# A change to a kernel

A Trainium2 kernel in raw Bass. Each change is traced through the code before it is run; then its result is given, and at the end why.

## The inputs

The reference program's inputs, by name, type and shape:

~~~text
L0_attn_x: float32 [4, 1024, 256]
L0_attn_Wq_down: float32 [256, 1024]
L0_attn_Wk_down: float32 [256, 1024]
L0_attn_Wv_down: float32 [256, 1024]
L0_attn_Wq_up_c: float32 [64, 8]
L0_attn_Wq_up_e: float32 [64, 8]
L0_attn_Wk_up_c: float32 [64, 8]
L0_attn_Wk_up_e: float32 [64, 8]
L0_attn_Wv_up: float32 [64, 16]
L0_attn_Wc: float32 [256, 256]
L0_ffn_router_w: float32 [8, 256]
L0_ffn_router_b: float32 [8]
L0_ffn_temperature: float32 [1]
L0_ffn_wg: float32 [8, 256, 512]
L0_ffn_wp: float32 [8, 256, 512]
L0_ffn_wo: float32 [8, 512, 256]
~~~

## The kernel

This version passes the check below. Parts that the changes do not touch are left out, as marked.

~~~python
import numpy as np
import concourse.bass as bass
from concourse import mybir
from contextlib import ExitStack
from collections import defaultdict
B, T, C, H, L, DH = 4, 1024, 256, 16, 64, 16
N = B * T
E, FF = 8, 512
NU = 16
GB = ((0, 1, 2), (3,))
GI = tuple(len(g) * T // 128 for g in GB)
HT = tuple(2 * n + E - 1 for n in GI)
HM = max(HT)
TILES = [(hf, i) for hf in range(2) for i in range(HT[hf])]
# ... lines 15 to 27 stand in the diff
    def add(self, *item):
        self.order.append(item)
    def job(self, *key):
        while self.held[self.turn % 3]:
            self.turn += 1
        k = self.turn % 3
        self.turn += 1
# ... lines 35 to 40 stand in the diff
        self.mark("act_x" if who == "A" else "dve_x", "f", *key)
class Lane:
    def __init__(self, most=1000):
        self.items, self.most = [], most
    def add(self, key, gen, weight, begin, end):
        self.items.append([key, gen, weight, begin, end, 0.0])
# ... lines 47 to 57 left out
    def finish(self, key):
        while any(it[0] == key for it in self.items):
            try:
                next(self.items[0][1])
            except StopIteration:
# ... lines 63 to 69 stand in the diff
                add("fold", i, a)
                job("fold", i, a)
                emptied("A", "fold", i, a)
# ... lines 73 to 84 left out
    def project(u):
        for ph in range(4):
# ... lines 87 to 121 stand in the diff
        yield 0.6
    def rstd(key):
        mark("rs", "rs", *key)
        add("rs0", *key)
# ... lines 126 to 143 stand in the diff
        add("el", b)
# ... lines 145 to 157 left out
        for part in "jklmnopq":
# ... lines 159 to 170 left out
    def clear_rows():
        for hf in range(2):
# ... lines 173 to 200 stand in the diff
            add("ot", u, q)
            job("ot", u, q)
            emptied("D", "ot", u, q)
# ... lines 204 to 210 left out
    U = 4608
    lanes = [Lane(1), Lane(), Lane(1), Lane(1), Lane()]
    lanes[4].add(("z", 0), clear_rows(), sum(HT), U * 1, U * 11)
    lanes[3].add(("r", 0), after(route(0)), 57, U * 13.07, U * 14.785)
    for u in range(NU):
# ... lines 216 to 222 stand in the diff
            lanes[2].add(("e", u // 4 - 1), batch_end(u // 4 - 1), 14, U * u + 1503, U * u + (2.0 if u < 12 else 0.674) * U)
    base = 0
    def spread(cols):
        for lane in lanes:
            lane.upto(base + cols)
# ... lines 228 to 233 left out
    for u in range(NU):
# ... lines 235 to 241 left out
        if u == 13:
            lanes[4].finish(("z", 0))
            lanes[2].finish(("e", 2))
        lanes[0].finish(("p", u + 2))
# ... lines 246 to 252 stand in the diff
        i0 = 8 * GB[hf][0]
# ... lines 254 to 274 left out
    early, late = rest(), combine(0, (24,))
# ... lines 276 to 325 left out
    def wait_ge(self, sem, value):
        if self.past.get(sem.name, 0) < value:
            self.past[sem.name] = value
            self.e.wait_ge(sem, value)
def program(nc, x, xT, wdT, wup_q, wup_k, wup_v, wc, cst, rope, rwT, rb, temp, wg, wp, wo, xs0, xs1, ys0, ys1, out):
    f32, f32r, bf, i32 = mybir.dt.float32, mybir.dt.float32r, mybir.dt.bfloat16, mybir.dt.int32
    ALU = mybir.AluOpType
    ACT = mybir.ActivationFunctionType
    AX = mybir.AxisListType.X
    NEG = -3.0e38
    xs, ys = (xs0, xs1), (ys0, ys1)
    pl_ = plan()
    order, at = pl_.order, pl_.at
    ctx = ExitStack()
    with ctx:
        def sb(name, shape, dt=f32, c=ctx):
            return c.enter_context(nc.sbuf_tensor(name, shape, dt))
# ... lines 343 to 364 stand in the diff
        lg = sb("lg", [128, 32, E])
# ... lines 366 to 376 left out
        dgm = sb("dgm", [24, 24])
# ... lines 378 to 382 left out
        WC = sb("WC", [128, 2, C + E])
# ... lines 384 to 394 stand in the diff
        ctx.enter_context(att)
# ... lines 396 to 403 left out
        XT1 = xt_("XT1")
# ... lines 405 to 418 stand in the diff
        att.close()
        W = sb("W", [128, E * WSZ])
        WH, WL = sb("WH", [128, 3, 2 * FF]), sb("WL", [128, 3, 2 * FF])
        xg, xh, xl = sb("xg", [128, 3, C]), sb("xh", [128, 2, 2, 128]), sb("xl", [128, 2, 2, 128])
# ... lines 423 to 425 left out
        def bank(*key):
            return X[:, pl_.bank[key], :]
        def claim(q, *key):
            was = pl_.before[key]
# ... lines 430 to 435 stand in the diff
            return q, kb, off, 512 - off
        def bcast_e(v, n):
            return v.unsqueeze(2).to_broadcast([128, n, E])
        def route_views(hf):
            nb, ni, i0 = len(GB[hf]), GI[hf], 8 * GB[hf][0]
            l = lg[:, i0:i0 + ni, :]
            l4 = l.rearrange("p (b i) e -> p b i e", b=nb)
            R = [r[:, 0:ni, :] for r in rt]
            Q = [r[:, 0:ni] for r in rs]
            Z = [r[:, 0:E] for r in re_]
# ... lines 446 to 452 left out
        @block.sync
# ... lines 454 to 460 stand in the diff
                    e.dma_start(UP[64 * a:64 * a + 64, i, 16 * a:16 * a + 16], w).then_inc(d_w[i], 16)
                e.dma_start(WD[i][:, :, :], wdT[i].rearrange("(j p) c -> p j c", p=128)).then_inc(d_w[i], 16)
            e.dma_start(XT[0][:, :, :], xTv[:, :, 0:T]).then_inc(d_xt[0], 16)
            e.dma_start(RP[:, :, :], rope).then_inc(d_c, 16)
            e.dma_start(WC[:, :, 0:C], wc.rearrange("(k p) n -> p k n", p=128)).then_inc(d_c, 16)
            e.dma_start(RW[:, :, :], rwT.rearrange("(k p) n -> p k n", p=128)).then_inc(d_c, 16)
            e.dma_start(RBT[:, 0:E], rb.partition_broadcast(128)).then_inc(d_c, 16)
# ... lines 468 to 488 stand in the diff
                    for sl in range(3):
                        for which, src in ((0, qo[sl]), (1, ko[sl])):
                            for h in range(2):
                                e.dma_start(KQ[s][64 * h + 16 * sl:64 * h + 16 * sl + 16, which, :, :],
                                            src[64 * which + 32 * h:64 * which + 32 * h + 32, :]).then_inc(d_kq[s], 16)
                elif kind == "mt":
# ... lines 495 to 510 stand in the diff
                    q.wait_ge(pool_init, 1)
# ... lines 512 to 532 stand in the diff
                    q.wait_ge(d_sc[hf], 32 * GI[hf])
# ... lines 534 to 541 left out
                elif kind == "co":
# ... lines 543 to 545 left out
                    else:
                        q.wait_ge(dve_co, at["co", n])
                    e.dma_start(out[n * 128:(n + 1) * 128, :], x1[:, n, :]).then_inc(d_o, 16)
            q.wait_ge(d_o, 16 * 32)
# ... lines 550 to 556 stand in the diff
                    b = claim(q, "fold", i, h)
# ... lines 558 to 588 left out
                elif kind == "pj":
                    u, ch, phase = a
# ... lines 591 to 621 stand in the diff
                    q.wait_ge(dve_mm, u + 1)
# ... lines 623 to 652 stand in the diff
                    u, h = a
                    b = claim(q, "ot", u, h)
                    q.wait_ge(act_o, 2 * u + h + 1)
                    for i in range(4):
                        t = e.transpose(b[:, i * 128:i * 128 + 128], ot[:, i * 128:i * 128 + 128], ident)
# ... lines 658 to 675 stand in the diff
                    nb, ni, i0, l, l4, R, Q, Z, Z2 = route_views(hf)
                    if step == "d":
                        b = claim(q, "r", hf, r, "d")
                        q.wait_ge(dve_z2, 3 * hf + r + 1)
                        e.transpose(b[0:nb * E, 0:128], Z2[0], ident).then_inc(pe_x, 1)
# ... lines 681 to 687 stand in the diff
                        e.matmul(b[:, 0:ni * E], ones, R[0].rearrange("p i e -> p (i e)"), start=True, stop=True).then_inc(pe_x, 1)
# ... lines 689 to 739 left out
        def _(e):
            q = Queue(e)
            e.preload_act_table_set("natural_log_exp_and_others")
            for kind, *a in order:
# ... lines 744 to 747 left out
                elif kind == "rw":
                    q.wait_ge(pe_x, at["x", "rw1"])
                    e.copy(WCT[:, :, :], bank("rw1").rearrange("p (a c) -> p a c", a=2)).then_inc(act_x, 1)
                elif kind == "pj":
# ... lines 752 to 785 stand in the diff
                    if u or h:
                        q.wait_ge(pe_x, at["x", "ot", u if h else u - 1, 1 - h])
# ... lines 788 to 799 stand in the diff
                    ve, r, tmp, nm = (lnr[i][:, 0:n] for i in range(4))
                    q.wait_ge(dve_ve, k)
                    e.activation(tmp, ve, ACT.Ln).then_inc(act_ln, 1)
                    q.wait_ge(act_ln, 2 * k - 1)
                    e.activation(r, tmp, ACT.Exp, scale=-0.5).then_inc(act_ln, 1)
                elif kind == "r":
                    hf, r, step = a
                    nb, ni, i0, l, l4, R, Q, Z, Z2 = route_views(hf)
# ... lines 808 to 856 left out
                elif kind == "co":
                    n, i = a
                    if i % 2:
                        q.wait_ge(dve_nm, 5 + (n >= 24))
                        e.activation(x1[:, n, :], x1[:, n, :], ACT.Identity, bias=lnr[3][:, i:i + 1],
                                     scale=lnr[1][:, i:i + 1]).then_inc(act_co, 1)
        @block.vector
        def _(e):
            q = Queue(e)
            chained = 0
            def link(t):
                nonlocal chained
                chained += 1
                t.then_inc(dve_c, 1)
# ... lines 871 to 881 left out
            e.memset(UP[:, :, :], 0.0).then_inc(dve_init, 1)
            e.memset(O[:, :], 0.0)
# ... lines 884 to 892 stand in the diff
                    b = bank("we", i)
                    q.wait_ge(pe_x, at["x", "we", i])
                    for ct in range(2):
                        src = b[:, ct * 256:ct * 256 + 256]
# ... lines 897 to 903 left out
                elif kind == "rw":
# ... lines 905 to 910 left out
                    e.tensor_copy(WC[:, :, C:C + E], bank("rw2")[:, 0:2 * E].rearrange("p (c e) -> p c e", c=2)).then_inc(dve_x, 1)
                    link(e.tensor_scalar(RBT[:, E:E + 1], RBT[:, E:E + 1], 0.1, None, ALU.max))
# ... lines 913 to 958 stand in the diff
                    b, g = u // 4, u % 4
                    q.wait_ge(pe_x, at["x", "ot", u, h])
                    if u or h:
                        q.wait_ge(dve_x, at["f", "ot", u if h else u - 1, 1 - h])
# ... lines 963 to 969 stand in the diff
                    b, n = a
                    z, d, p = x1[:, b * 8 + n, :], lg[:, b * 8 + n, :], n % 2
# ... lines 972 to 978 stand in the diff
                    linked()
                    link(e.bn_stats(st6[:, p, :], z))
                    linked()
                    link(e.bn_aggr(mv[:, n, :], st6[:, p, :]))
                elif kind == "rs0":
                    n = a[-1]
                    k = at["rs", *a]
                    ve = lnr[0][:, 0:n]
# ... lines 987 to 996 left out
                elif kind == "rs1":
                    n = a[-1]
                    k = at["rs", *a]
                    ve, r, tmp, nm = (lnr[i][:, 0:n] for i in range(4))
# ... lines 1001 to 1016 left out
                elif kind == "r":
                    hf, r, step = a
                    nb, ni, i0, l, l4, R, Q, Z, Z2 = route_views(hf)
# ... lines 1020 to 1171 left out
        def _(e):
# ... lines 1173 to 1176 left out
            e.iota(REV[:, :], pattern=[[-1, E]], base=E, channel_multiplier=0, allow_small_or_imprecise_dtypes=True).then_inc(pool_init, 1)
            for kind, *a in order:
                if kind == "pj":
# ... lines 1180 to 1192 stand in the diff
                    elif phase == 3:
                        q.wait_ge(act_part, at["h", u, ch])
                        e.tensor_tensor(pl[:, cs].bitcast(f32r), t1[:, ch, :], ph[:, cs], ALU.subtract).then_inc(pool_rope, 1)
                elif kind == "s":
# ... lines 1197 to 1204 stand in the diff
                    q.wait_ge(dve_nm, b + 1)
# ... lines 1206 to 1229 left out
                elif kind == "cw":
                    hf, = a
# ... lines 1232 to 1238 stand in the diff
                        q.wait_ge(dve_yg, n - 3)
# ... lines 1240 to 1244 left out
def kernel(**inputs):
    import concourse.bacc as bacc
    from concourse.bass_utils import run_bass_kernel_spmd
# ... lines 1248 to 1256 stand in the diff
    rope = np.zeros((16, 2, T), np.float32)
    rope[:8, 0] = 1.0
# ... lines 1259 to 1271 stand in the diff
    }
# ... lines 1273 to 1281 left out
~~~

## The check

Each version is built for the chip and then run in the instruction-level simulator with its race detector on. The run must end, and the outputs must be finite and agree with the reference within bounds. A version can fail by a data race, a semaphore race, a deadlock, NaN or inf, wrong values, a read of memory that it has not written, or a refusal by the build. The simulator fills memory that was never written with NaN and refuses most reads of bytes that still belong to an earlier tile. The race detector takes semaphore waits and drains, with what follows from them, as order. Queue order serves between TensorE's matmuls and transposes, except in the row-tile case below; on another engine it does not order a compute instruction's write after an earlier compute instruction's read, whatever the distance. It also counts as data races, when nothing orders them, two engines on one PSUM bank and 32-partition quadrant, reads included; two matmuls from different row tiles of one tiling mode into one bank and quadrant; and two Pool instructions in which different Q7 cores both read or both write the same 16 partitions, the cores being counted from each operand's start partition. A wait on an engine's compute instruction covers its earlier compute instructions. Most reads of SBUF or PSUM bytes last written under another tensor's name are refused, padding included.

## Change 1, to the kernel above

~~~diff
--- before.py
+++ after.py
@@ -15,13 +15,18 @@
 NT = len(TILES)
 WSZ = 2 * FF * 2 + 4 * C
 STEPS = [(q, kb) for q in range(2) for kb in range(4 * q + 4)]
-MAXES = [(p, qb, k0, min((qb + 1) * 128, k0 + 512)) for p in range(2) for qb in range(8)
-         for k0 in range(0, (qb + 1) * 128, 512)]
+ROWS = (0, 2, 4, 6, 1, 5, 3, 7)
+BANKS = (([(7, 0, 512, 0)], 28, 1), ([(7, 512, 1024, 0)], 29, 1), ([(6, 0, 512, 0)], 15, 1),
+         ([(4, 512, 640, 0), (6, 512, 896, 128)], 11, 4), ([(5, 0, 512, 0)], 23, 1),
+         ([(1, 0, 256, 0), (5, 512, 768, 256)], 18, 4), ([(4, 0, 512, 0)], 8, 1), ([(3, 0, 512, 0)], 24, 1),
+         ([(0, 0, 128, 0), (2, 0, 384, 128)], 3, 4))
+MAXES = [(p, *bank) for p in range(2) for bank in BANKS]
 EDGE = [n for n, (q, kb) in enumerate(STEPS) if kb >= 4 * q]
 class Plan:
     def __init__(self):
         self.order, self.at, self.count = [], {}, defaultdict(int)
         self.bank, self.before, self.left, self.held, self.turn = {}, {}, [None] * 3, [False] * 3, 0
+        self.score = {}
     def mark(self, sem, *key):
         self.count[sem] += 1
         self.at[key] = self.count[sem]
@@ -35,6 +40,8 @@
         self.held[k] = True
         self.bank[key], self.before[key] = k, self.left[k]
         self.mark("pe_x", "x", *key)
+    def sjob(self, *key):
+        self.score[key] = len(self.score)
     def emptied(self, who, *key):
         k = self.bank[key]
         self.held[k], self.left[k] = False, (who, *key)
@@ -63,7 +70,7 @@
                 self.items.pop(0)
 def plan():
     p = Plan()
-    add, mark, job, emptied = p.add, p.mark, p.job, p.emptied
+    add, mark, job, emptied, sjob = p.add, p.mark, p.job, p.emptied, p.sjob
     def fold():
         for i in range(3):
             for a in range(2):
@@ -87,35 +94,31 @@
             for ch in range(2):
                 add("pj", u, ch, ph)
                 if ph == 0:
-                    job("pj", u, ch)
-                    emptied("A", "pj", u, ch)
+                    sjob("pj", u, ch)
                     mark("pool_rope", "A", u, ch)
-                elif ph == 1:
-                    mark("dve_swap", "swap", u, ch)
                 elif ph == 2:
                     mark("pool_rope", "B", u, ch)
                     mark("pool_rope", "C", u, ch)
-                else:
+                elif ph == 3:
                     mark("act_part", "h", u, ch)
                     mark("pool_rope", "D", u, ch)
                 yield 1
         add("pd", u)
     def values(b):
-        for i in range(8):
+        for i in range(4):
             add("v", b, i)
-            job("v", b, i)
-            emptied("A", "v", b, i)
-            yield 0.5
+            sjob("v", b, i)
+            yield 1
     def maxima(u):
-        for n, (p, qb, k0, k1) in enumerate(MAXES):
+        for n in range(len(MAXES)):
             add("m", u, n)
             for a in range(2):
                 job("m", u, n, a)
             for a in range(2):
                 emptied("D", "m", u, n, a)
-            yield (k1 - k0) / 480 + 0.14
+            yield 1
         add("mm", u)
-        yield 1.159
+        yield 0.5
         add("mt", u)
         job("mt", u)
         emptied("D", "mt", u)
@@ -126,18 +129,22 @@
         yield 0.6
         add("rs1", *key)
     def batch_end(b):
-        for i in range(9):
-            if i < 8:
+        for i in range(5):
+            if i < 4:
                 add("et", b, i)
-                job("et", b, i)
-                emptied("A", "et", b, i)
-                yield 0.4
+                if b < B - 1:
+                    sjob("et", b, i)
+                else:
+                    job("et", b, i)
+                    emptied("A", "et", b, i)
+                yield 0.8
             if i == 0:
                 continue
-            add("ep", b, i - 1)
-            job("ep", b, i - 1)
-            emptied("D", "ep", b, i - 1)
-            yield 1.0
+            for n in (2 * i - 2, 2 * i - 1):
+                add("ep", b, n)
+                job("ep", b, n)
+                emptied("D", "ep", b, n)
+                yield 1.0
         yield from rstd(("e", b, 8))
         add("en", b)
         yield 1.5
@@ -173,28 +180,28 @@
             for h in range(HT[hf]):
                 add("z", hf, h)
                 yield 1
-    pending = []
+    pending, late = [], []
+    def values_product():
+        u, n = late.pop(0)
+        add("pv", u, n)
+        q, kb = STEPS[n]
+        if kb == 4 * q + 3:
+            add("oc", u, q)
+            pending.append((u, q))
     def attend(u, spread):
-        cols, late = 0, None
-        def pv(n):
-            add("pv", u, n)
-            q, kb = STEPS[n]
-            if kb == 4 * q + 3:
-                add("oc", u, q)
-                pending.append((u, q))
+        cols = 0
         for n, (q, kb) in enumerate(STEPS):
             w = 512 - max(0, kb * 128 - q * 512)
             for pr in range(2):
                 add("s", u, n, pr)
+                sjob("s", u, n, pr)
                 spread(cols + (0.35, 0.484)[pr] * w)
             turn_out()
-            if late is not None:
-                pv(late)
+            if len(late) == 2:
+                values_product()
             cols += w
-            late = n
+            late.append((u, n))
             spread(cols)
-        pv(late)
-        spread(4608)
     def turn_out():
         while pending:
             u, q = pending.pop(0)
@@ -216,7 +223,7 @@
         if u + 2 < NU:
             lanes[0].add(("p", u + 2), project(u + 2), 8, U * u - 1785 * (u > 0), U * u + 3214)
         if u + 1 < NU:
-            lanes[1].add(("m", u + 1), maxima(u + 1), 27, U * u - 300 * (u > 0), U * (u + 1) - 300)
+            lanes[1].add(("m", u + 1), maxima(u + 1), 19.1, U * u - 900 * (u > 0), U * (u + 1) - 900)
         if u % 4 == 2 and u // 4 + 1 < B:
             lanes[2].add(("v", u // 4 + 1), values(u // 4 + 1), 4, U * u, U * u + 4000)
         if u % 4 == 0 and u:
@@ -246,7 +253,9 @@
         lanes[1].finish(("m", u + 1))
         if u % 4 == 3:
             lanes[2].finish(("v", b + 1))
-    turn_out()
+    while late:
+        values_product()
+        turn_out()
     lanes[3].finish(("r", 0))
     add("moe")
     def combine(hf, groups):
@@ -343,22 +352,22 @@
         def sem(name):
             return ctx.enter_context(nc.semaphore(name))
         pe_x, pe_s, pe_pv, pe_up = (sem(n) for n in ("pe_x", "pe_s", "pe_pv", "pe_up"))
-        act_x, act_p, act_o, act_part, act_fn, act_ln, act_w, act_relu, act_ca, act_co, act_xh = (
-            sem("act_" + n) for n in ("x", "p", "o", "part", "fn", "ln", "w", "relu", "ca", "co", "xh"))
-        dve_x, dve_swap, dve_mm, dve_mb, dve_init, dve_we, dve_c, dve_ve, dve_nm, dve_lg, dve_fn, dve_z2, dve_mask, dve_pos, dve_wgt, dve_eid, dve_co, dve_yg, dve_wl, dve_h = (
-            sem("dve_" + n) for n in ("x", "swap", "mm", "mb", "init", "we", "c", "ve", "nm", "lg", "fn", "z2", "mask", "pos",
+        act_x, act_s, act_o, act_part, act_fn, act_ln, act_w, act_relu, act_ca, act_co, act_xh = (
+            sem("act_" + n) for n in ("x", "s", "o", "part", "fn", "ln", "w", "relu", "ca", "co", "xh"))
+        dve_x, dve_mm, dve_init, dve_we, dve_c, dve_ve, dve_nm, dve_lg, dve_fn, dve_z2, dve_mask, dve_pos, dve_wgt, dve_eid, dve_co, dve_yg, dve_wl, dve_h = (
+            sem("dve_" + n) for n in ("x", "mm", "init", "we", "c", "ve", "nm", "lg", "fn", "z2", "mask", "pos",
                                       "wgt", "eid", "co", "yg", "wl", "h"))
         pool_rope, pool_init, pool_nrm, pool_wl, pool_tri = (sem("pool_" + n) for n in ("rope", "init", "nrm", "wl", "tri"))
         d_cst, d_c, d_x, d_z, d_fw, d_o = (sem("d_" + n) for n in ("cst", "c", "x", "z", "fw", "o"))
         d_w, d_kq, d_m, d_g, d_one = ([sem(f"d_{n}{i}") for i in range(3)] for n in ("w", "kq", "m", "g", "one"))
-        d_xt, d_sc = ([sem(f"d_{n}{i}") for i in range(2)] for n in ("xt", "sc"))
+        d_xt, d_sc, d_sw = ([sem(f"d_{n}{i}") for i in range(2)] for n in ("xt", "sc", "sw"))
         d_y = [[sem(f"d_y{hf}{i}") for i in range(2)] for hf in range(2)]
         d_cb = [sem(f"d_cb{i}") for i in range(4)]
         S = [ctx.enter_context(nc.psum_tensor(f"S{i}", [128, 2, 512], f32)) for i in range(2)]
         O = ctx.enter_context(nc.psum_tensor("O", [128, 512], f32))
         X = ctx.enter_context(nc.psum_tensor("X", [128, 3, 512], f32))
-        CST = sb("CST", [128, 5, 128])
-        ident, maskd, upper, ones = (CST[:, i, :] for i in range(4))
+        CST = sb("CST", [128, 3, 128])
+        ident, upper, ones = (CST[:, i, :] for i in range(3))
         x1 = sb("x1", [128, 32, 256])
         wgt = sb("wgt", [128, 2, 32])
         posi = sb("posi", [128, 2, 32], i32)
@@ -384,11 +393,10 @@
         UP = sb("UP", [128, 3, 32])
         ot = sb("ot", [128, 512])
         rec = sb("rec", [128, 4, 4])
-        yT = sb("yT", [128, 2, 2, 128])
-        mx = sb("mx", [128, 2, 32, 2])
-        MQ = sb("MQ", [128, 512], bf)
+        yT = sb("yT", [128, 2, 2, 2, 128])
+        mx = sb("mx", [128, 2, 4, 32])
+        BM = sb("BM", [128, 4, 128], bf)
         mm_ = sb("mm", [128, 32])
-        mT = sb("mT", [32, 2, 128])
         mb = sb("mb", [32, 2, 2, 128])
         zt = sb("zt", [128, C])
         att = ExitStack()
@@ -405,14 +413,14 @@
         RP = sb("RP", [128, 2, T], c=att)
         WE = sb("WE", [128, 2, 3 * C + E], c=att)
         tr, tq, t1 = (sb(n, [128, 2, 512], c=att) for n in ("tr", "tq", "t1"))
-        ph, pl = (sb(n, [128, T], c=att) for n in ("ph", "pl"))
+        ph, pl = (n[:, :, :].rearrange("p a t -> p (a t)") for n in (tr, t1))
         with ExitStack() as before:
-            WD2 = sb("WD2", [128, 8, C], c=before)
+            WD2, BMF = sb("WD2", [128, 8, C], c=before), sb("BMF", [128, 4, 128], c=before)
         KQ2 = kq_("KQ2")
         KQ0 = kq_("KQ0")
         with ExitStack() as before:
             FT, WCT = sb("FT", [128, 3, 2, C], c=before), sb("WCT", [128, 2, C], c=before)
-        P = sb("P", [128, 2, 2, 2, 512], c=att)
+        P = sb("P", [128, 2, 3, 2, 512], c=att)
         V1 = sb("V1", [128, 8, H, 17], c=att)
         XT, V, KQ, WD = [XT0, XT1], [V0, V1], [KQ0, KQ1, KQ2], [WD0, WD1, WD2]
         yn = [yn0, yn1[:, :].rearrange("p (i c) -> p i c", i=8)]
@@ -430,6 +438,15 @@
             if was:
                 q.wait_ge(act_x if was[0] == "A" else dve_x, at["f", *was[1:]])
             return bank(*key)
+        def half(*key):
+            return S[pl_.score[key] % 2]
+        def claim_half(q, *key):
+            k = pl_.score[key]
+            if k >= 2:
+                q.wait_ge(act_s, k - 1)
+            return half(*key)
+        def scored(*key):
+            return pl_.score[key] + 1
         def width(n):
             q, kb = STEPS[n]
             off = max(0, kb * 128 - q * 512)
@@ -454,7 +471,8 @@
         def _(e):
             q = Queue(e)
             xTv = xT.rearrange("(k p) t -> p k t", p=128)
-            e.dma_start(CST[:, :, :], cst).then_inc(d_cst, 16)
+            e.dma_start(CST[:, :, :], cst[:, 0:3, :]).then_inc(d_cst, 16)
+            e.dma_start(BMF[:, :, :], cst[:, 3:7, :]).then_inc(d_cst, 16)
             q.wait_ge(dve_init, 1)
             for i, w in enumerate((wup_q, wup_k, wup_v)):
                 for a in range(2):
@@ -468,21 +486,32 @@
             e.dma_start(RBT[:, E:E + 1], temp.partition_broadcast(128)).then_inc(d_c, 16)
             e.dma_start(XT[1][:, :, :], xTv[:, :, T:2 * T]).then_inc(d_xt[1], 16)
             e.dma_start(x1[:, :, :], x.rearrange("(i p) c -> p i c", p=128)).then_inc(d_x, 16)
-            q.wait_ge(d_cst, 16)
+            q.wait_ge(d_cst, 32)
             for i in range(3):
                 if i:
                     q.wait_ge(pe_x, at["x", "fold", 2, 1])
+                    q.wait_ge(dve_init, 2)
                 for a in range(2):
                     for n in range(2):
                         e.dma_start(KQ[i][64 * a + 48 + n:64 * a + 49 + n, 1, :, :].rearrange("o p (q t) -> o (p q) t", q=8),
-                                    CST[0:16, 3, :]).then_inc(d_one[i], 16)
+                                    CST[0:16, 2, :]).then_inc(d_one[i], 16)
             loaded = 0
             for kind, *a in order:
-                if kind == "pd":
+                if kind == "pj" and a[2] == 1:
+                    u, ch, phase = a
+                    q.wait_ge(act_s, scored("pj", u, ch))
+                    if u:
+                        q.wait_ge(d_kq[(u - 1) % 3], 192 * ((u - 1) // 3 + 1))
+                    else:
+                        q.wait_ge(dve_init, 2)
+                    for row in range(16, 128, 32):
+                        e.dma_start(tr[row:row + 8, ch, :], tq[row + 8:row + 16, ch, :]).then_inc(d_sw[ch], 16)
+                        e.dma_start(tr[row + 8:row + 16, ch, :], tq[row:row + 8, ch, :]).then_inc(d_sw[ch], 16)
+                elif kind == "pd":
                     u, = a
                     s = u % 3
                     if u >= 3:
-                        q.wait_ge(pe_s, 24 * (u - 2))
+                        q.wait_ge(pe_s, scored("s", u - 3, 11, 1))
                     q.wait_ge(pe_x, at["x", "fold", 2, 1])
                     q.wait_ge(pool_rope, at["D", u, 1])
                     qo, ko = (ph, ph, pl), (ph, pl, ph)
@@ -495,16 +524,16 @@
                     u, = a
                     s = u % 3
                     if u >= 3:
-                        q.wait_ge(pe_s, 24 * (u - 2))
-                    q.wait_ge(dve_mb, u + 1)
+                        q.wait_ge(pe_s, scored("s", u - 3, 11, 1))
+                    q.wait_ge(dve_x, at["f", "mt", u])
                     for n in range(2):
                         for h in range(2):
                             e.dma_start(KQ[s][64 * h + 48 + n:64 * h + 49 + n, 0, :, :].rearrange("o p (q t) -> o (p q) t", q=8),
                                         mb[16 * h:16 * h + 16, u % 2, n, :]).then_inc(d_m[s], 16)
                 elif kind == "xt":
                     b, = a
-                    q.wait_ge(pe_x, at["x", "pj", 4 * (b - 2) + 3, 1])
-                    q.wait_ge(pe_x, at["x", "v", b - 2, 7])
+                    q.wait_ge(pe_s, scored("pj", 4 * (b - 2) + 3, 1))
+                    q.wait_ge(pe_s, scored("v", b - 2, 3))
                     e.dma_start(XT[b % 2][:, :, :], xTv[:, :, b * T:(b + 1) * T]).then_inc(d_xt[b % 2], 16)
                 elif kind == "z":
                     hf, h = a
@@ -512,21 +541,25 @@
                     e.dma_start(xs[hf][h * 128:h * 128 + 128, :], zt[:, :]).then_inc(d_z, 16)
                 elif kind == "fw":
                     u, = a
-                    q.wait_ge(pe_s, 24 * u)
-                    q.wait_ge(pe_x, at["x", "pj", 15, 1])
-                    q.wait_ge(pe_x, at["x", "v", 3, 7])
-                    q.wait_ge(pe_x, at["x", "et", 2, 7])
+                    q.wait_ge(pe_s, scored("s", u - 1, 11, 1))
+                    q.wait_ge(pe_s, scored("pj", 15, 1))
+                    q.wait_ge(pe_s, scored("v", 3, 3))
+                    q.wait_ge(pe_s, scored("et", 2, 3))
                     q.wait_ge(pe_pv, 12 * 12)
                     q.wait_ge(pool_rope, at["D", 15, 1])
                     q.wait_ge(d_kq[0], 192 * 6)
-                    for i in range(loaded, 20 if u == 14 else 24):
+                    for i in range(loaded, 18 if u == 14 else 22):
                         src, w = ((wg, FF), (wp, FF), (wo, C))[i % 3]
                         e.dma_start(W[:, i * 1024:i * 1024 + 1024].rearrange("p (k f) -> p k f", f=w),
                                     src[i // 3].rearrange("(k p) f -> p k f", p=128)).then_inc(d_fw, 16)
-                    loaded = 20
+                    loaded = 18
                 elif kind == "moe":
                     q.wait_ge(pe_pv, 192)
                     q.wait_ge(pe_x, at["x", "ot", 15, 1])
+                    for i in range(22, 24):
+                        src, w = ((wg, FF), (wp, FF), (wo, C))[i % 3]
+                        e.dma_start(W[:, i * 1024:i * 1024 + 1024].rearrange("p (k f) -> p k f", f=w),
+                                    src[i // 3].rearrange("(k p) f -> p k f", p=128)).then_inc(d_fw, 16)
                 elif kind == "fe":
                     j, = a
                     hf, i = TILES[j]
@@ -550,7 +583,7 @@
         @block.tensor
         def _(e):
             q = Queue(e)
-            q.wait_ge(d_cst, 16)
+            q.wait_ge(d_cst, 32)
             for kind, *a in order:
                 if kind == "fold":
                     i, h = a
@@ -591,31 +624,39 @@
                     if phase:
                         continue
                     n, g = u // 4, u % 4
-                    b = claim(q, "pj", u, ch)
+                    b = claim_half(q, "pj", u, ch)
                     q.wait_ge(d_xt[n % 2], 16 * (n // 2 + 1))
                     q.wait_ge(dve_x, at["f", "we", 1])
                     for kt in range(2):
-                        t = e.matmul(b, WE[:, kt, g * 128:g * 128 + 128], XT[n % 2][:, kt, ch * 512:ch * 512 + 512],
+                        t = e.matmul(b[:, 0, :], WE[:, kt, g * 128:g * 128 + 128], XT[n % 2][:, kt, ch * 512:ch * 512 + 512],
                                      start=kt == 0, stop=kt == 1)
-                    t.then_inc(pe_x, 1)
+                    t.then_inc(pe_s, 1)
                 elif kind == "v":
                     n, i = a
-                    b = claim(q, "v", n, i)
+                    b = claim_half(q, "v", n, i)
                     q.wait_ge(d_xt[n % 2], 16 * (n // 2 + 1))
                     q.wait_ge(dve_x, at["f", "rw0"])
-                    for kt in range(2):
-                        t = e.matmul(b[:, 0:264], XT[n % 2][:, kt, i * 128:i * 128 + 128], WE[:, kt, 512:776], start=kt == 0, stop=kt == 1)
-                    t.then_inc(pe_x, 1)
+                    for h in range(2):
+                        j = 256 * i + 128 * h
+                        for kt in range(2):
+                            t = e.matmul(b[:, h, 0:264], XT[n % 2][:, kt, j:j + 128], WE[:, kt, 512:776], start=kt == 0, stop=kt == 1)
+                    t.then_inc(pe_s, 1)
                 elif kind == "m":
                     u, n = a
-                    p, qb, k0, k1 = MAXES[n]
-                    two = [claim(q, "m", u, n, h) for h in range(2)]
+                    p, segments, slot, many = MAXES[n]
                     q.wait_ge(d_kq[u % 3], 192 * (u // 3 + 1))
-                    for h, b in enumerate(two):
-                        rows = slice(64 * h, 64 * h + 48)
-                        e.matmul(b[:, 0:k1 - k0], KQ[u % 3][rows, 0, p, qb * 128:qb * 128 + 128].bitcast(f32r),
-                                 KQ[u % 3][rows, 1, p, k0:k1].bitcast(f32r),
-                                 start=True, stop=True).then_inc(pe_x, 1)
+                    q.wait_ge(dve_init, 2)
+                    for h in range(2):
+                        b = claim(q, "m", u, n, h)
+                        rows, both = slice(64 * h, 64 * h + 48), slice(64 * h, 64 * h + 64)
+                        for qb, k0, k1, c in segments:
+                            c1, edge = c + k1 - k0, k1 == (qb + 1) * 128
+                            t = e.matmul(b[:, c:c1], KQ[u % 3][rows, 0, p, qb * 128:qb * 128 + 128].bitcast(f32r),
+                                         KQ[u % 3][rows, 1, p, k0:k1].bitcast(f32r), start=True, stop=not edge, skip_group_check=True)
+                            if edge:
+                                e.matmul(b[:, c1 - 128:c1], BM[both, 0, :], BM[both, 2, :], start=False, stop=False, skip_group_check=True)
+                                t = e.matmul(b[:, c1 - 64:c1], BM[both, 1, :], BM[both, 3, 64:128], start=False, stop=True, skip_group_check=True)
+                        t.then_inc(pe_x, 1)
                 elif kind == "mt":
                     u, = a
                     b = claim(q, "mt", u)
@@ -623,30 +664,29 @@
                     e.transpose(b[0:32, 0:128], mm_[:, :], ident).then_inc(pe_x, 1)
                 elif kind == "s":
                     u, n, pr = a
-                    s, g = u % 3, 12 * u + n
+                    s = u % 3
                     qh, kb, off, w = width(n)
-                    if g:
-                        q.wait_ge(act_p, 2 * g + pr - 1)
+                    b = claim_half(q, "s", u, n, pr)
                     q.wait_ge(d_kq[s], 192 * (u // 3 + 1))
                     q.wait_ge(d_m[s], 64 * (u // 3 + 1))
                     q.wait_ge(d_one[s], 64)
                     for h in range(2):
                         rows = slice(64 * h, 64 * h + 50)
-                        t = e.matmul(S[pr][:, h, 0:w], KQ[s][rows, 1, pr, kb * 128:kb * 128 + 128].bitcast(f32r),
+                        t = e.matmul(b[:, h, 0:w], KQ[s][rows, 1, pr, kb * 128:kb * 128 + 128].bitcast(f32r),
                                      KQ[s][rows, 0, pr, qh * 512 + off:qh * 512 + 512].bitcast(f32r), start=True, stop=True)
                     t.then_inc(pe_s, 1)
                 elif kind == "pv":
                     u, n = a
                     b, g, k = u // 4, u % 4, 12 * u + n
                     qh, kb, off, w = width(n)
-                    q.wait_ge(act_p, 2 * k + 2)
+                    q.wait_ge(act_s, scored("s", u, n, 1))
                     if n in EDGE:
                         q.wait_ge(pool_tri, 2 * (8 * u + EDGE.index(n) + 1))
-                    q.wait_ge(act_x, at["f", "v", b, 7])
+                    q.wait_ge(act_s, scored("v", b, 3))
                     if kb == 0:
                         q.wait_ge(act_o, 2 * u + qh)
                     for j in range(4):
-                        t = e.matmul(O[32 * j:32 * j + 17, off:512], V[b % 2][:, kb, g * 4 + j, :], P[:, j // 2, k % 2, j % 2, 0:w],
+                        t = e.matmul(O[32 * j:32 * j + 17, off:512], V[b % 2][:, kb, g * 4 + j, :], P[:, j // 2, k % 3, j % 2, 0:w],
                                      start=kb == 0, stop=kb == 4 * qh + 3, skip_group_check=True)
                     t.then_inc(pe_pv, 1)
                 elif kind == "ot":
@@ -658,18 +698,23 @@
                     t.then_inc(pe_x, 1)
                 elif kind == "et":
                     n, i = a
-                    b = claim(q, "et", n, i)
                     q.wait_ge(dve_x, at["f", "ot", 4 * n + 3, 1])
-                    for kt in range(2):
-                        t = e.transpose(b[:, kt * 128:kt * 128 + 128], yn[n % 2][:, i, kt * 128:kt * 128 + 128], ident)
-                    t.then_inc(pe_x, 1)
+                    b = claim_half(q, "et", n, i)[:, 0, :] if n < B - 1 else claim(q, "et", n, i)
+                    for h in range(2):
+                        for kt in range(2):
+                            j = 256 * h + 128 * kt
+                            t = e.transpose(b[:, j:j + 128], yn[n % 2][:, 2 * i + h, kt * 128:kt * 128 + 128], ident)
+                    t.then_inc(pe_s if n < B - 1 else pe_x, 1)
                 elif kind == "ep":
                     n, i = a
                     b = claim(q, "ep", n, i)
-                    q.wait_ge(act_x, at["f", "et", n, i])
+                    if n < B - 1:
+                        q.wait_ge(act_s, scored("et", n, i // 2))
+                    else:
+                        q.wait_ge(act_x, at["f", "et", n, i // 2])
                     q.wait_ge(dve_x, at["f", "rw2"])
                     for kt in range(2):
-                        t = e.matmul(b[:, 0:264], yT[:, i % 2, kt, :], WC[:, kt, :], start=kt == 0, stop=kt == 1)
+                        t = e.matmul(b[:, 0:264], yT[:, i // 2 % 2, i % 2, kt, :], WC[:, kt, :], start=kt == 0, stop=kt == 1)
                     t.then_inc(pe_x, 1)
                 elif kind == "r":
                     hf, r, step = a
@@ -681,7 +726,7 @@
                     elif step == "f":
                         b = claim(q, "r", hf, r, "f")
                         q.wait_ge(dve_mask, 4 * hf + r + 1)
-                        e.matmul(b[:, 0:nb * E], CST[0:nb * E, 3, :], dgm[0:nb * E, 0:nb * E], start=True, stop=True).then_inc(pe_x, 1)
+                        e.matmul(b[:, 0:nb * E], CST[0:nb * E, 2, :], dgm[0:nb * E, 0:nb * E], start=True, stop=True).then_inc(pe_x, 1)
                     elif step == "h":
                         b = claim(q, "r", hf, r, "h")
                         q.wait_ge(act_fn, at["fn", hf, r, "g"])
@@ -752,34 +797,33 @@
                     u, ch, phase = a
                     cs = slice(ch * 512, ch * 512 + 512)
                     if phase == 0:
-                        q.wait_ge(pe_x, at["x", "pj", u, ch])
+                        q.wait_ge(pe_s, scored("pj", u, ch))
                         if u:
                             q.wait_ge(pool_rope, at["B", u - 1, ch])
-                        e.copy(tq[:, ch, :], bank("pj", u, ch)).then_inc(act_x, 1)
+                        e.copy(tq[:, ch, :], half("pj", u, ch)[:, 0, :]).then_inc(act_s, 1)
                     elif phase == 3:
                         q.wait_ge(pool_rope, at["C", u, ch])
-                        if u:
-                            q.wait_ge(d_kq[(u - 1) % 3], 192 * ((u - 1) // 3 + 1))
                         e.copy(ph[:, cs].bitcast(f32r), t1[:, ch, :]).then_inc(act_part, 1)
                 elif kind == "v":
                     b, i = a
-                    X_ = bank("v", b, i)
-                    q.wait_ge(pe_x, at["x", "v", b, i])
+                    b2 = half("v", b, i)
+                    q.wait_ge(pe_s, scored("v", b, i))
                     q.wait_ge(dve_init, 2)
                     if b >= 2:
                         q.wait_ge(pe_pv, 48 * (b - 1))
-                    e.copy(V[b % 2][:, i, :, 0:16], X_[:, 0:256].rearrange("p (h d) -> p h d", h=H))
-                    e.copy(lg[:, b * 8 + i, :], X_[:, 256:264]).then_inc(act_x, 1)
+                    e.copy(V[b % 2][:, 2 * i:2 * i + 2, :, 0:16], b2[:, :, 0:256].rearrange("p i (h d) -> p i h d", h=H))
+                    j = b * 8 + 2 * i
+                    e.copy(lg[:, j:j + 2, :], b2[:, :, 256:264]).then_inc(act_s, 1)
                 elif kind == "s":
                     u, n, pr = a
                     g = 12 * u + n
                     w = width(n)[3]
-                    q.wait_ge(pe_s, 2 * g + pr + 1)
-                    if g >= 2:
-                        q.wait_ge(pe_pv, g - 1)
+                    q.wait_ge(pe_s, scored("s", u, n, pr))
+                    if g >= 3:
+                        q.wait_ge(pe_pv, g - 2)
                     elif g == 0:
                         q.wait_ge(pe_x, at["x", "rw2"])
-                    e.activation(P[:, pr, g % 2, :, 0:w], S[pr][:, :, 0:w], ACT.Exp, scale=0.25).then_inc(act_p, 1)
+                    e.activation(P[:, pr, g % 3, :, 0:w], half("s", u, n, pr)[:, :, 0:w], ACT.Exp, scale=0.25).then_inc(act_s, 1)
                 elif kind == "oc":
                     u, h = a
                     q.wait_ge(pe_pv, 12 * u + (4 if h == 0 else 12))
@@ -788,12 +832,16 @@
                     e.copy(ot[:, :], O[:, :]).then_inc(act_o, 1)
                 elif kind == "et":
                     b, i = a
-                    q.wait_ge(pe_x, at["x", "et", b, i])
                     if i >= 2:
-                        q.wait_ge(pe_x, at["x", "ep", b, i - 2])
+                        q.wait_ge(pe_x, at["x", "ep", b, 2 * i - 3])
                     elif b:
-                        q.wait_ge(pe_x, at["x", "ep", b - 1, i + 6])
-                    e.copy(yT[:, i % 2, :, :], bank("et", b, i)[:, 0:256].rearrange("p (k t) -> p k t", k=2)).then_inc(act_x, 1)
+                        q.wait_ge(pe_x, at["x", "ep", b - 1, 2 * i + 5])
+                    if b < B - 1:
+                        q.wait_ge(pe_s, scored("et", b, i))
+                        e.copy(yT[:, i % 2, :, :, :], half("et", b, i)[:, 0, :].rearrange("p (i k t) -> p i k t", i=2, k=2)).then_inc(act_s, 1)
+                    else:
+                        q.wait_ge(pe_x, at["x", "et", b, i])
+                        e.copy(yT[:, i % 2, :, :, :], bank("et", b, i).rearrange("p (i k t) -> p i k t", i=2, k=2)).then_inc(act_x, 1)
                 elif kind == "rs0":
                     n = a[-1]
                     k = at["rs", *a]
@@ -884,9 +932,9 @@
             e.memset(mx[:, :, :, :], NEG)
             for v in V:
                 e.memset(v[:, :, :, 16], 1.0)
-            e.memset(MQ[:, 0:384], 0.0)
-            q.wait_ge(d_cst, 16)
-            e.tensor_copy(MQ[:, 384:512], maskd).then_inc(dve_init, 1)
+            e.memset(tr[:, :, :], 0.0)
+            q.wait_ge(d_cst, 32)
+            e.tensor_copy(BM[:, :, :], BMF[:, :, :]).then_inc(dve_init, 1)
             for kind, *a in order:
                 if kind == "we":
                     i, = a
@@ -913,46 +961,37 @@
                     linked()
                     link(e.reciprocal(RBT[:, E + 1:E + 2], RBT[:, E:E + 1]))
                     ts(RBT[:, 0:E], RBT[:, 0:E], RBT[:, E + 1:E + 2], ALU.mult)
-                elif kind == "pj":
-                    u, ch, phase = a
-                    if phase == 1:
-                        q.wait_ge(act_x, at["f", "pj", u, ch])
-                        if u:
-                            q.wait_ge(pool_rope, at["C", u - 1, ch])
-                        e.stream_shuffle(tr[:, ch, :], tq[:, ch, :], [i ^ 2 for i in range(32)]).then_inc(dve_swap, 1)
                 elif kind == "m":
                     u, n = a
-                    p, qb, k0, k1 = MAXES[n]
-                    w = k1 - k0
+                    p, segments, slot, many = MAXES[n]
                     if u >= 2:
                         q.wait_ge(dve_mm, u - 1)
                     for h in range(2):
-                        b, i = bank("m", u, n, h), 16 * h + 8 * p + qb
                         q.wait_ge(pe_x, at["x", "m", u, n, h])
-                        if k1 < (qb + 1) * 128:
-                            t = e.tensor_reduce(mx[:, u % 2, i, 0:1], b[:, 0:w], AX, ALU.max)
-                        else:
-                            t = e.tensor_tensor_reduce(b[:, 0:w], b[:, 0:w], MQ[:, 512 - w:512], 1.0, NEG, ALU.add, ALU.max,
-                                                       mx[:, u % 2, i, 1:2])
-                        t.then_inc(dve_x, 1)
+                        e.tensor_reduce(mx[:, u % 2, 2 * h + p, slot:slot + many], bank("m", u, n, h).rearrange("p (n k) -> p n k", n=many),
+                                        AX, ALU.max).then_inc(dve_x, 1)
                 elif kind == "mm":
                     u, = a
                     q.wait_ge(dve_x, at["f", "m", u, len(MAXES) - 1, 1])
                     if u:
                         q.wait_ge(pe_x, at["x", "mt", u - 1])
-                    e.tensor_reduce(mm_[:, :], mx[:, u % 2, :, :], AX, ALU.max).then_inc(dve_mm, 1)
+                    into = mm_[:, :].rearrange("q (h j i o) -> q o h i j", h=4, j=2, i=2)
+                    e.tensor_reduce(mm_[:, :].rearrange("q (h r o) -> q o h r", h=4, r=4)[:, 0],
+                                    mx[:, u % 2, :, 0:16].rearrange("q h (r n) -> q h r n", n=4), AX, ALU.max)
+                    e.tensor_reduce(into[:, 1], mx[:, u % 2, :, 16:32].rearrange("q h (i j n) -> q h i j n", i=2, j=2), AX,
+                                    ALU.max).then_inc(dve_mm, 1)
                 elif kind == "mt":
                     u, = a
                     s = u % 2
                     q.wait_ge(pe_x, at["x", "mt", u])
                     if u >= 2:
-                        q.wait_ge(dve_mb, u - 1)
+                        q.wait_ge(dve_x, at["f", "mt", u - 2])
                         q.wait_ge(d_m[(u - 2) % 3], 64 * ((u - 2) // 3 + 1))
-                    e.tensor_scalar(mT[:, s, :], bank("mt", u)[0:32, 0:128], -1.0, None, ALU.mult).then_inc(dve_x, 1)
-                    q.wait_ge(dve_x, at["f", "mt", u])
-                    link(e.tensor_copy(mb[:, s, 0, :].bitcast(f32r), mT[:, s, :]))
+                    m = bank("mt", u)[0:32, 0:128]
+                    link(e.tensor_scalar(mb[:, s, 0, :].bitcast(f32r), m, -1.0, None, ALU.mult))
                     linked()
-                    e.tensor_tensor(mb[:, s, 1, :].bitcast(f32r), mT[:, s, :], mb[:, s, 0, :], ALU.subtract).then_inc(dve_mb, 1)
+                    e.scalar_tensor_tensor(out=mb[:, s, 1, :].bitcast(f32r), in0=m, scalar=-1.0, in1=mb[:, s, 0, :], op0=ALU.mult,
+                                           op1=ALU.subtract).then_inc(dve_x, 1)
                 elif kind == "ot":
                     u, h = a
                     v = bank("ot", u, h).rearrange("p (a h d) -> p a h d", a=4, h=4)
@@ -963,7 +1002,7 @@
                     link(e.reciprocal(rec[:, :, :], v[:, :, :, 16]))
                     linked()
                     if b >= 2:
-                        q.wait_ge(pe_x, at["x", "et", b - 2, 7])
+                        q.wait_ge(pe_s, scored("et", b - 2, 3))
                     e.tensor_tensor(yn[b % 2][:, h * 4:h * 4 + 4, g * 64:g * 64 + 64].rearrange("p a (h d) -> p a h d", h=4),
                                     v[:, :, :, 0:16], rec[:, :, :].unsqueeze(3).to_broadcast([128, 4, 4, 16]), ALU.mult).then_inc(dve_x, 1)
                 elif kind == "ep":
@@ -972,7 +1011,7 @@
                     bk = bank("ep", b, n)
                     q.wait_ge(pe_x, at["x", "ep", b, n])
                     q.wait_ge(d_x, 16)
-                    q.wait_ge(act_x, at["f", "v", b, 7])
+                    q.wait_ge(act_s, scored("v", b, 3))
                     linked()
                     link(e.tensor_tensor(z, bk[:, 0:256], z, ALU.add))
                     e.tensor_tensor(d, bk[:, 256:264], d, ALU.add).then_inc(dve_x, 1)
@@ -1180,13 +1219,13 @@
                     u, ch, phase = a
                     cs = slice(ch * 512, ch * 512 + 512)
                     if phase == 0:
-                        q.wait_ge(act_x, at["f", "pj", u, ch])
+                        q.wait_ge(act_s, scored("pj", u, ch))
                         q.wait_ge(d_c, 80)
                         if u:
-                            q.wait_ge(pool_rope, at["D", u - 1, ch])
+                            q.wait_ge(d_kq[(u - 1) % 3], 192 * ((u - 1) // 3 + 1))
                         e.tensor_tensor(t1[:, ch, :], tq[:, ch, :], RP[:, 0, cs], ALU.mult).then_inc(pool_rope, 1)
                     elif phase == 2:
-                        q.wait_ge(dve_swap, at["swap", u, ch])
+                        q.wait_ge(d_sw[ch], 128 * (u + 1))
                         e.tensor_tensor(tr[:, ch, :], tr[:, ch, :], RP[:, 1, cs], ALU.mult).then_inc(pool_rope, 1)
                         q.wait_ge(pool_rope, at["B", u, ch])
                         e.tensor_tensor(t1[:, ch, :], t1[:, ch, :], tr[:, ch, :], ALU.add).then_inc(pool_rope, 1)
@@ -1197,8 +1236,8 @@
                     u, n, pr = a
                     if n in EDGE:
                         g = 12 * u + n
-                        q.wait_ge(act_p, 2 * g + pr + 1)
-                        e.affine_select(P[:, pr, g % 2, :, 0:128], P[:, pr, g % 2, :, 0:128], pattern=[[0, 2], [1, 128]],
+                        q.wait_ge(act_s, scored("s", u, n, pr))
+                        e.affine_select(P[:, pr, g % 3, :, 0:128], P[:, pr, g % 3, :, 0:128], pattern=[[0, 2], [1, 128]],
                                         compare_op=ALU.is_ge, fill=zero, base=0, channel_multiplier=-1).then_inc(pool_tri, 1)
                 elif kind == "en":
                     b, = a
@@ -1232,7 +1271,7 @@
                     for s_ in range(2):
                         q.wait_ge(d_y[hf][s_], 16 * sum(t[0] == hf and k % 2 == s_ for k, t in enumerate(TILES)))
                     q.wait_ge(dve_pos, 2 * hf + 2)
-                    q.wait_ge(pe_x, at["x", "et", 3, 7])
+                    q.wait_ge(pe_x, at["x", "et", 3, 3])
                 elif kind == "cg":
                     n, = a
                     if n >= 4:
@@ -1248,9 +1287,10 @@
     a = {k: np.asarray(v) for k, v in inputs.items()}
     c = np.ascontiguousarray
     p = np.arange(128)
-    cst = np.stack([np.eye(128), np.where(p[None, :] <= p[:, None], 0.0, -3.0e38),
-                    np.where(p[:, None] < p[None, :], 1.0, 0.0), np.ones((128, 128)),
-                    np.where(p[None, :] >= p[:, None], 0.0, -3.0e38)], 1).astype(np.float32)
+    r64 = p[:, None] % 64
+    sel = [np.where(p[None, :] == r64 + 64 * i, 1.0, 0.0) for i in range(2)]
+    later = [np.where(p[None, :] > r64 + 64 * i, -3.0e38, 0.0) for i in range(2)]
+    cst = np.stack([np.eye(128), np.where(p[:, None] < p[None, :], 1.0, 0.0), np.ones((128, 128)), *sel, *later], 1).astype(np.float32)
     inv = (1.0 / np.float32(10000.0) ** (np.arange(0, 8, 2, dtype=np.float32) / np.float32(8))).astype(np.float32)
     fr = np.arange(T, dtype=np.float32)[:, None] * inv[None, :]
     cos, sin = (f(np.concatenate([fr, fr], 1)).astype(np.float32).T for f in (np.cos, np.sin))
@@ -1259,13 +1299,14 @@
     rope[8:, 0] = cos
     rope[8::2, 1] = -sin[0::2]
     rope[9::2, 1] = sin[1::2]
-    rope = c(np.tile(np.repeat(rope, 2, 0), (4, 1, 1)))
+    perm = [*range(8), *range(8, 16, 2), *range(9, 16, 2)]
+    rope = c(np.tile(np.repeat(rope[perm], 2, 0), (4, 1, 1)))
     x = a["L0_attn_x"].reshape(N, C)
     wdT = np.stack([a[f"L0_attn_W{n}_down"].T for n in "qkv"])
     arrays = {
         "x": c(x), "xT": c(x.T), "wdT": c(wdT),
-        "wup_q": c(np.concatenate([a["L0_attn_Wq_up_c"], a["L0_attn_Wq_up_e"]], 1)),
-        "wup_k": c(np.concatenate([a["L0_attn_Wk_up_c"], a["L0_attn_Wk_up_e"]], 1)),
+        "wup_q": c(np.concatenate([a["L0_attn_Wq_up_c"], a["L0_attn_Wq_up_e"]], 1)[:, perm]),
+        "wup_k": c(np.concatenate([a["L0_attn_Wk_up_c"], a["L0_attn_Wk_up_e"]], 1)[:, perm]),
         "wup_v": c(a["L0_attn_Wv_up"]), "wc": c(a["L0_attn_Wc"]), "cst": cst, "rope": rope,
         "rwT": c(a["L0_ffn_router_w"].T), "rb": c(a["L0_ffn_router_b"]), "temp": c(a["L0_ffn_temperature"]),
         "wg": c(a["L0_ffn_wg"]), "wp": c(a["L0_ffn_wp"]), "wo": c(a["L0_ffn_wo"]),
~~~

### Trace

1. Hunks in order.
- ROWS, BANKS, MAXES: causal row blocks packed into full 512-column X banks. `Plan.score` and `sjob` number the users of the two S halves.
- project, values, maxima and batch_end: pj, v and et (b<3) move from X to S; v and et work in pairs.
- attend: pv lags s by two steps and crosses units. The m lane window moves.
- Semaphores: act_p, dve_swap and dve_mb go; act_s and d_sw come.
- SBUF: CST has 3 planes, BM and BMF are new, yT doubles, mx becomes [128,2,4,32], ph and pl become views of tr and t1, P gets three slots.
- sync: swap DMAs; fw chunks 18, 22, 24.
- PE: bias matmuls in m. DVE: one reduce per bank, two reduces in mm, mt in two instructions.
- Host: new cst, head-dim permutation.

2. Does BANKS cover every causal block? Row 7 has 0-512 (slot 28) and 512-1024 (29). Row 6 has 0-512 (15) and 512-896 (12-14). Row 5 has 0-512 (23) and 512-768 (20, 21). Row 4 has 0-512 (8) and 512-640 (11). Row 3 has slot 24, row 2 slots 4-6, row 1 slots 18-19, row 0 slot 3. Groups of four slots are therefore rows 0,2,4,6,1,5,3,7. Each bank sums to 512 columns (128+384, 256+256), so the reduce over 512 reads no unwritten column. Unused slots hold NEG from the memset.

3. Does mm put them back? mm_ column is 8*(2h+p)+qb. First reduce: o=0, column 8h+2r, rows 0,2,4,6. Second: `"q (h j i o) -> q o h i j"`, o=1, column 8h+4j+2i+1. Input groups (i,j) = (0,0),(0,1),(1,0),(1,1) are rows 1,5,3,7, and the columns are 1,5,3,7. It agrees. The input has four free dims (h,i,j,n), which fits the four-pair operand. Only the second reduce increments dve_mm, and a wait on it covers the first.

4. Is the mask right? `edge` holds for 1024/row 7, 896/6, 768/5, 640/4, 512/3, 384/2, 256/1 and 128/0 only. sel0 picks m = r for r in 0..63 and later0 gives -3e38 where k>m. sel1 picks m = r+64 with later1 on columns 64:128, which suffices since a masked k exceeds 64 there. No element gets -3e38 twice; bf16 holds -3e38. Rows 64h..64h+63 contain a full copy through `p % 64`.

5. Do two segments in one bank break has_written? The Trainium skill's PSUM page says first_mm clears the bank's bits, not its data, and the next matmul without it adds where bits are set. Bank (4,512..640),(6,512..896): segment one starts, sets columns 0-127, gets both biases, and is finished before segment two starts. Segment two sets 128-511 and its biases fall on 384-511. Nothing later accumulates on segment one. The two h halves use different X banks, so row tiles do not meet in one bank; each claim waits for the bank's last reader. The increment sits on the last matmul of the bank.

6. BM origin: BMF is DMA'd (d_cst 32), copied to BM, then dve_init 2; PE waits for 2. BMF lies after WD2: 8192+2048 = 10240 bytes, under KQ2's 2*2*1024*4 = 16384. The ones DMA into KQ0 does not touch it, and i=1,2 wait for dve_init 2. That closes the overlay.

7. S halves. Job k takes half k%2 and waits act_s ≥ k-1, the release of job k-2. Each of pj, v, s and et(b<3) increments pe_s once and act_s once, in `order` order, which is also `sjob` order. v's two ACT copies increment on the second. First trips: k=0,1 no wait, k=2 waits 1. The count is exact. In v and s the two h outputs lie in separate banks of the half.

8. P slots. ACT s at g≥3 waits pe_pv ≥ g-2, so pv(g-3) is complete. Is that pv earlier in order? At step g-1 `late` holds g-3 and g-2, and pv(g-3) is emitted before s(g). Across a unit: n=0 emits pv(u-1,10), n=1 emits pv(u-1,11) and oc(u-1,1), n=2 turns out ot(u-1,1) before emitting pv(u,0), which waits act_o 2u, met by that oc. After u=15 the loop emits pv 10 and 11 with turn_out after each. No cycle.

9. Does batch_end start before ot(4b+3,1)? That ot is emitted at n=2, column about 896+0.484*256 to 1152. The lane begins at 1503. No PE inversion.

10. Swap. ch needs eight DMAs per trip: rows 16,48,80,112 times two, 128 counts; the Pool waits `128 * (u + 1)`. Next swap on ch waits for pj u+1 on ACT, which waits for B(u), which is behind the Pool's wait, so no increment can stand in for another. B(u) also guards tq against the DMA's read. Permuted dims put evens on rows 16-23 and odds on 24-31 of each 32, so the exchange pairs 2k with 2k+1; wup_q, wup_k and both rope planes share `perm`.

11. Who owns tr's other rows? memset before dve_init 2 writes zeros; later trips find ph values there, finite, times RP plane 1, which is 0 in those rows. The tensor name stays tr. u=0 waits dve_init 2; u≥1 waits d_kq of u-1 (12 DMAs, 192), which covers reads of ph and pl. Pool A waits the same before writing t1. ACT writes ph after C, the last reader of tr. D works in place on t1, elementwise, after act_part.

12. mt: `scalar_tensor_tensor` has one PSUM and one SBUF input, both from partition 0; result -m - mb0. `linked()` orders the read of mb0. f-mt now covers both writes; DMA waits for it, and mb reuse waits d_m.

13. yT: et(i) waits ep 2i-3, the last reader of slot i%2; at a batch start ep(b-1, 2i+5) gives 5 and 7, correct. ep reads `i // 2 % 2, i % 2`. Batch 3 stays on X with matching act_x marks.

14. fw: att loses 8 KiB ahead of KQ2, and chunks are 4096 bytes, so 20→18 and 24→22. The last two reach into KQ0 and go after pe_pv 192. At 14, KQ2 and KQ0 stay untouched; at 15, s(14) frees KQ2. The total of 24 is unchanged.

15. Space: P +8 KiB against ph/pl -8 KiB; yT +2048, mx +512, BM +1024, MQ -1024, mT -1024, CST -1024: +512 bytes outside att. The total cannot be formed from what is printed. Left-out lines that might name an old key cannot be judged.

16. Maxima(u+1) now begins at 3708 columns of unit u-1, while pd(u+1) is due by 3214, so d_kq is not waited for ahead of its pj on PE.

17. Weighing: no fault follows from a printed line. The riskiest access is the swap DMA into tr, aliased with ph; it is closed by `q.wait_ge(d_kq[(u - 1) % 3], 192 * ((u - 1) // 3 + 1))` together with B's wait on d_sw. The forecast is a pass, with the remaining doubt on builder limits and the small growth in space.

Verdict before the run: it passes the check (chance of passing: 82 in 100).

### Result

The version passed the check. It also gave the right result on a Trainium2 chip.

## Why change 1 passed

A near version failed with a data race:

~~~text
RaceCondition: Single-core race (core 0)
WRITE(W) without proper synchronization with prior op READ(KQ2) which is PE instruction #3441, but this WRITE is only synchronized with PE instructions through #3436. The current op is SDMA packets on HWDGE queue of SP (qSPDynamicHW) engines 0,1,2,3,4,5,6,7,8,9,10,11,12,13,14,15 (#637 on engine 0).
Prior Instruction I-5841 :  PE Matmult wait:S[d_m2]>=320 out=[dt.float32@S0_set:[[1024, 128], [1, 512]]] in=[dt.float32r@KQ2_set:[[4096, 50], [1, 512]], dt.float32r@KQ2_set+2048:[[4096, 50], [1, 128]]] start_tensor_calc=True stop_tensor_calc=True tile_size=(64, 128) tile_position=(0, 0) 
[cut]
~~~

From that version to this one:

~~~diff
--- before.py
+++ after.py
@@ -549,12 +549,16 @@
                     q.wait_ge(pool_rope, at["D", 15, 1])
                     q.wait_ge(d_kq[0], 192 * 6)
-                    for i in range(loaded, 20 if u == 14 else 24):
+                    for i in range(loaded, 18 if u == 14 else 22):
                         src, w = ((wg, FF), (wp, FF), (wo, C))[i % 3]
                         e.dma_start(W[:, i * 1024:i * 1024 + 1024].rearrange("p (k f) -> p k f", f=w),
                                     src[i // 3].rearrange("(k p) f -> p k f", p=128)).then_inc(d_fw, 16)
-                    loaded = 20
+                    loaded = 18
                 elif kind == "moe":
                     q.wait_ge(pe_pv, 192)
                     q.wait_ge(pe_x, at["x", "ot", 15, 1])
+                    for i in range(22, 24):
+                        src, w = ((wg, FF), (wp, FF), (wo, C))[i % 3]
+                        e.dma_start(W[:, i * 1024:i * 1024 + 1024].rearrange("p (k f) -> p k f", f=w),
+                                    src[i // 3].rearrange("(k p) f -> p k f", p=128)).then_inc(d_fw, 16)
                 elif kind == "fe":
                     j, = a
~~~

The fragile place is the weight prefetch. `W` is allocated after `att.close()`, so it overlays the attention tensors. Making `ph` and `pl` views of `tr` and `t1` removes two 4096-byte tensors allocated ahead of `KQ2`. `KQ2` and `KQ0` therefore move down by two 4096-byte chunks relative to `W`.

The new bounds follow that move. `18 if u == 14 else 22` stops short of `KQ2` at u=14. At u=15, `scored("s", u - 1, 11, 1)` waits for unit 14's last score matmul before chunks 18 to 21 reach into `KQ2`. Chunks 22 and 23 follow `q.wait_ge(pe_pv, 192)`.

The near version kept 20 and 24. Its message shows an SP-queue DMA writing over a PE read of `KQ2`. `d_m2>=320` is 64*(14//3+1), so the reader is unit 14's score matmul. At u=14 the prefetch waits only for unit 13's scores, so the writer is likely chunk 18 or 19. Chunks 22 and 23 at u=15 would likewise meet unit 15's `KQ0` reads (not run).

The deciding rule, one tensor's bytes reused only after a wait or an explicit drain that covers its last reader, comes from the check and the message. The absolute offsets are not printed; the two-chunk shift is computed.

The trace in hindsight. The forecast was right. Step 14 decided it: it derived the 8 KiB shift, the new bounds 18 and 22, and the wait that frees `KQ2`, which is the fault the near version shows. Step 14 took the starting offset from the old bound of 20, since some allocations are left out, and the near run bears the two-chunk shift out. Step 17 ranked the aliased `tr` above the prefetch as riskiest, though the near version failed at the prefetch. Step 15 left the space total and possible old keys in left-out lines open; the build and the run settle both.

To carry over. When tensors are removed from or aliased in a region that a later tensor overlays, recompute which chunk of the later tensor falls on which old tensor, and check that each early write waits for that tensor's last reader.
